# Conditioned transformer block with expert adapter and Gram-Schmidt subspace projection

A Trainium2 kernel in raw Bass, and a series of changes to it. Each change is traced through the code, then its result is given.

A set-up block builds masks, embeddings and modulation terms. A second block then orthonormalises the `R` = 32 rows of U and V, held in `uv`, and runs the down projection of `x` in `NST` = 16 steps beside it. For each row the tensor engine writes the products with `uv` into both banks of `ps_o`; the scalar engine sums the squares of one, GPSIMD takes the square root, and the vector engine updates `uv`. Counting semaphores order these engines: `gs_row`, `gs_sq`, `gs_norm`, `gs_dve` and `gs_go` for the rows, and `x_in`, `dn_tr`, `dn_xt`, `dn_mm` and `dn_act` for the projection. A last block pipelines the front, attention, post and rear stages of the layer over rounds.

## The inputs

The reference program's inputs, by name, type and shape:

~~~text
x: float32 [128, 64, 256]
itok_B_0_15: int32 [128]
itok_B_34_63: int32 [128]
fside_Bx16xSxS_0: float32 [128, 16, 64, 64]
condB_theta: float32 [128]
condB_phi: float32 [128]
condB_safetyscore: float32 [128]
mask_Bx1xSxS_bk0: bool [128, 1, 64, 64]
L0_cond_down_W: float32 [64, 256]
L0_cond_down_b: float32 [64]
L0_cond_up_W: float32 [256, 64]
L0_cond_up_b: float32 [256]
L0_cond_expert_W: float32 [16, 64, 64]
L0_cond_expert_b: float32 [16, 64]
L0_cond_domain_emb: float32 [16, 64]
L0_cond_ln_gamma: float32 [256]
L0_cond_ln_beta: float32 [256]
L1_cond_W_ada: float32 [256, 512]
L1_cond_b_ada: float32 [512]
L1_cond_Wq: float32 [256, 256]
L1_cond_bq: float32 [256]
L1_cond_Wk: float32 [256, 256]
L1_cond_bk: float32 [256]
L1_cond_Wv: float32 [256, 256]
L1_cond_bv: float32 [256]
L1_cond_Wo: float32 [256, 256]
L1_cond_bo: float32 [256]
L1_cond_W1: float32 [256, 1024]
L1_cond_b1: float32 [1024]
L1_cond_W2: float32 [1024, 256]
L1_cond_b2: float32 [256]
L1_cond_g2: float32 [256]
L1_cond_beta2: float32 [256]
L3_cond_U: float32 [256, 32]
L3_cond_V: float32 [256, 32]
L3_cond_safety_bias: float32 [256]
L3_cond_gate_w1: float32 [64, 256]
L3_cond_gate_b1: float32 [64]
L3_cond_gate_w2: float32 [1, 64]
L3_cond_gate_b2: float32 [1]
L3_cond_resp_w: float32 [256, 32]
L3_cond_resp_b: float32 [256]
~~~

## The kernel

This version passes the check below. Parts that the changes do not touch are left out, as marked.

~~~python
from contextlib import ExitStack
import numpy as np
import concourse.bass as bass
from concourse import mybir
ALU = mybir.AluOpType
ACT = mybir.ActivationFunctionType
AX = mybir.AxisListType.X
F32 = mybir.dt.float32
BF16 = mybir.dt.bfloat16
I32 = mybir.dt.int32
U8 = mybir.dt.uint8
P = 128
B, S, D = 128, 64, 256
H, DH = 16, 16
A = 64
E = 16
F = 1024
R = 32
KC = D // P
FC = F // P
TILE_B = P // S
NT = B // TILE_B
ST = 4
NST = NT // ST
STB = ST * TILE_B
N = ST * P
SLOTS = 4
GRP = 4
VW = DH + 1
LN_EPS = 1e-5
GS_EPS = 1e-8
MASKED = -1e30
TWO_PI = (6.28125, 1.93500518798828125e-3, 3.0199159819567e-7)
PI_IN = 3.1415925
COLS = {}
# ... lines 36 to 41 left out
NCOL = _at
# ... lines 43 to 45 left out
    def at(self, step, rnd):
        return rnd * self.per + (self.steps.index(step) + 1)
# ... lines 48 to 53 left out
def build(nc, a, out):
    ctx = ExitStack()
    with ctx:
        def sb(name, shape, dt=F32):
            return ctx.enter_context(nc.sbuf_tensor(name, shape, dt))
        def sem(name):
            return ctx.enter_context(nc.semaphore(name))
        ps_s = ctx.enter_context(nc.psum_tensor("ps_s", [P, 2, 512], F32))
        ps_o = ctx.enter_context(nc.psum_tensor("ps_o", [P, 2, 512], F32))
        ps_l = ctx.enter_context(nc.psum_tensor("ps_l", [P, 4, 512], F32))
# ... lines 64 to 94 left out
        uv = gs.enter_context(nc.sbuf_tensor("uv", [2 * R, D], F32))
        vcopy = gs.enter_context(nc.sbuf_tensor("vcopy", [R, D], F32))
        basis_t = gs.enter_context(nc.sbuf_tensor("basis_t", [P, KC, D], F32))
        basis_r = gs.enter_context(nc.sbuf_tensor("basis_r", [P, KC, R], F32))
        gmask = gs.enter_context(nc.sbuf_tensor("gmask", [2 * R, P], F32))
        rmod = gs.enter_context(nc.sbuf_tensor("rmod", [2 * R, 1], F32))
        cnt = gs.enter_context(nc.sbuf_tensor("cnt", [2 * R, 1], F32))
        halfs = gs.enter_context(nc.sbuf_tensor("halfs", [2 * R, 1], F32))
        gseps = gs.enter_context(nc.sbuf_tensor("gseps", [2 * R, 1], F32))
        scr = ExitStack()
        with scr, nc.Block() as block:
            def tmp(name, shape, dt=F32):
                return scr.enter_context(nc.sbuf_tensor(name, shape, dt))
            loaded = scr.enter_context(nc.semaphore("loaded"))
            made = scr.enter_context(nc.semaphore("made"))
            dchain = scr.enter_context(nc.semaphore("dchain"))
            pchain = scr.enter_context(nc.semaphore("pchain"))
            achain = scr.enter_context(nc.semaphore("achain"))
            tchain = scr.enter_context(nc.semaphore("tchain"))
# ... lines 114 to 131 left out
            LOADS = 0
# ... lines 133 to 143 left out
            LOADS = 16 * len(loads)
            @block.sync
            def _(sp):
                for dst, src in loads:
                    sp.dma_start(dst, src).then_inc(loaded, 16)
            @block.gpsimd
            def _(pool):
                n = [0]
                def link(ins):
                    n[0] += 1
                    ins.then_inc(pchain, 1)
                    pool.wait_ge(pchain, n[0])
                link(nc.gpsimd.memset(ident[:], 0.0))
                link(nc.gpsimd.affine_select(out=ident[:], in_=ident[:], compare_op=ALU.not_equal, fill=1.0, base=0,
                                             pattern=[[-1, P]], channel_multiplier=1))
                link(nc.gpsimd.tensor_copy(ident16[:], ident[:]))
                link(nc.gpsimd.tensor_copy(fold[0:S, :], ident[0:S, 0:S]))
                link(nc.gpsimd.tensor_copy(fold[S:P, :], ident[S:P, S:P]))
                link(nc.gpsimd.memset(gmask[:], 0.0))
                link(nc.gpsimd.memset(gmask[0:R, 0:R], 1.0))
                link(nc.gpsimd.memset(gmask[R:2 * R, R:2 * R], 1.0))
                link(nc.gpsimd.iota(rmod[0:R, :], pattern=[[0, 1]], base=0, channel_multiplier=1,
                                    allow_small_or_imprecise_dtypes=True))
                link(nc.gpsimd.iota(rmod[R:2 * R, :], pattern=[[0, 1]], base=0, channel_multiplier=1,
                                    allow_small_or_imprecise_dtypes=True))
                link(nc.gpsimd.iota(oi[0:A, :], pattern=[[0, 1]], base=0, channel_multiplier=1,
                                    allow_small_or_imprecise_dtypes=True))
                link(nc.gpsimd.iota(oi[A:P, :], pattern=[[0, 1]], base=0, channel_multiplier=1,
                                    allow_small_or_imprecise_dtypes=True))
                link(nc.gpsimd.iota(eno[:], pattern=[[0, 1]], base=0, channel_multiplier=1,
                                    allow_small_or_imprecise_dtypes=True))
                link(nc.gpsimd.memset(cnt[:], 0.0))
                link(nc.gpsimd.memset(neghalf[:], -0.5))
                link(nc.gpsimd.memset(eps[:], LN_EPS))
                link(nc.gpsimd.memset(gseps[:], GS_EPS))
                nc.gpsimd.memset(halfs[:], 0.5).then_inc(made, 1)
            @block.tensor
            def _(pe):
                pe.wait_ge(loaded, LOADS)
                pe.wait_ge(made, 1)
                pe.wait_ge(dchain, D_EMB)
                for m in range(2 * KC):
                    for k in range(KC):
                        last = nc.tensor.matmul(ps_l[:, 0, m * B:(m + 1) * B], wada[:, k, m * P:(m + 1) * P], emb[:, k, :],
                                                start=(k == 0), stop=(k == KC - 1))
                last.then_inc(tchain, 1)
                hot = erf_[:].rearrange("e t (j h) -> e t j h", h=TILE_B)
                for h in range(TILE_B):
                    for t in range(2):
                        last = nc.tensor.matmul(ps_l[h * A:(h + 1) * A, 1, 0:NT], etab[:, t, :], hot[:, t, :, h],
                                                start=(t == 0), stop=(t == 1))
                last.then_inc(tchain, 1)
            @block.scalar
            def _(act):
                act.wait_ge(dchain, D_RED)
                nc.scalar.activation(sc[:, 0], red[:], ACT.Sin).then_inc(achain, 1)
                nc.scalar.activation(sc[:, 1], kf[:], ACT.Sin).then_inc(achain, 1)
                act.wait_ge(achain, 2)
                nc.scalar.activation(th[:], sc[:, :, 0, :], ACT.Tanh, scale=0.5).then_inc(achain, 1)
                nc.scalar.activation(modh[:], tokf[:, 2, :], ACT.Tanh, scale=0.5).then_inc(achain, 1)
            @block.vector
            def _(dve):
                n = [0]
                def link(ins):
                    n[0] += 1
                    ins.then_inc(dchain, 1)
                    dve.wait_ge(dchain, n[0])
                v = nc.vector
                dve.wait_ge(loaded, LOADS)
                dve.wait_ge(made, 1)
                link(v.tensor_scalar(maskneg[:], mask8[:], MASKED, None, ALU.mult))
                link(v.tensor_copy(ang[:, 0, :], ti[:]))
                link(v.tensor_scalar(ang[:, 0, :], ang[:, 0, :], 40.0, cols[:, COLS["freq"]], ALU.mult, ALU.mult))
                link(v.memset(ang[:, 1:3, NT:B], 0.0))
                link(v.tensor_copy(ang[:, 1:3, 0:NT], tokf[:, 0:2, :]))
                link(v.tensor_scalar(kf[:], ang[:], 1.0 / (2.0 * np.pi), None, ALU.mult))
                link(v.tensor_copy(ki[:], kf[:]))
                link(v.tensor_copy(kf[:], ki[:]))
                src = ang
                for part in TWO_PI:
                    link(v.scalar_tensor_tensor(red[:], kf[:], -part, src[:], ALU.mult, ALU.add))
                    src = red
                link(v.tensor_scalar(red[:], red[:], PI_IN, -PI_IN, ALU.min, ALU.max))
                link(v.scalar_tensor_tensor(kf[:], red[:], -1.0, red[:], ALU.mult, ALU.max))
                link(v.tensor_scalar(kf[:], kf[:], -1.0, float(np.pi / 2), ALU.mult, ALU.add))
                assert n[0] == D_RED, n[0]
                dve.wait_ge(achain, 4)
                link(v.tensor_scalar(th[:], th[:], 0.5, 0.5, ALU.mult, ALU.add))
                link(v.tensor_tensor(emb[:], th[:], sc[:, :, 0, :], ALU.mult))
                link(v.tensor_scalar(modh[:], modh[:], 0.25, 0.25, ALU.mult, ALU.add))
                for j, ang_no in ((0, 1), (2, 2)):
                    for q in range(2):
                        link(v.tensor_copy(rot_c[:, :, j + q], sc[:, 1, ang_no, 0:NT]))
                        link(v.tensor_scalar(rot_s[:, :, j + q], sc[:, 0, ang_no, 0:NT], 1.0 if q == 0 else -1.0, None, ALU.mult))
                link(v.tensor_copy(idf[:, 0, :], idi[:]))
                link(v.tensor_scalar(idf[:, 1, :], idf[:, 0, :], 0.0, None, ALU.is_ge))
                link(v.tensor_scalar(idf[:, 2, :], idf[:, 0, :], float(E - 1), None, ALU.is_le))
                link(v.tensor_tensor(idf[:, 1, :], idf[:, 1, :], idf[:, 2, :], ALU.mult))
                link(v.tensor_scalar(idf[:, 0, :], idf[:, 0, :], 0.0, float(E), ALU.max, ALU.min))
                link(v.tensor_scalar(idf[:, 0, :], idf[:, 0, :], float(-E), None, ALU.add))
                link(v.tensor_tensor(idf[:, 0, :], idf[:, 0, :], idf[:, 1, :], ALU.mult))
                link(v.tensor_scalar(idf[:, 0, :], idf[:, 0, :], float(E), float(A), ALU.add, ALU.mult))
                link(v.tensor_scalar(gidx[:], idf[:, 0, :], oi[:], None, ALU.add))
                link(v.tensor_copy(erf_[:, 2, :], eri[:]))
                link(v.tensor_scalar(erf_[:, 0, :], erf_[:, 2, :], eno[:], None, ALU.is_equal))
                link(v.tensor_scalar(erf_[:, 2, :], erf_[:, 2, :], 0.0, float(E - 1), ALU.max, ALU.min))
                link(v.tensor_scalar(erf_[:, 1, :], erf_[:, 2, :], eno[:], None, ALU.is_equal))
                assert n[0] == D_EMB, n[0]
                link(v.tensor_scalar(tanh_b1[:], cols[:, COLS["b1"]], 0.851, None, ALU.mult))
                link(v.tensor_scalar(half_b1[:], cols[:, COLS["b1"]], 0.5, None, ALU.mult))
                link(v.tensor_scalar(half_gb2[:], cols[:, COLS["gate_b2"]], 0.5, None, ALU.mult))
                link(v.tensor_scalar(cols[:, COLS["bq"]], cols[:, COLS["bq"]], 0.25, None, ALU.mult))
                dve.wait_ge(tchain, 2)
                for k in range(KC):
                    link(v.tensor_scalar(scale1[:, k, :], ps_l[:, 0, k * B:(k + 1) * B],
                                         cols[:, COLS["b_scale"].start + k:COLS["b_scale"].start + k + 1], 1.0, ALU.add, ALU.add))
                    link(v.tensor_scalar(shift[:, k, :], ps_l[:, 0, (KC + k) * B:(KC + k + 1) * B],
                                         cols[:, COLS["b_shift"].start + k:COLS["b_shift"].start + k + 1], None, ALU.add))
                link(v.tensor_copy(bias_e[:], ps_l[:, 1, 0:NT]))
        with gs, ExitStack() as scr, nc.Block() as block:
            sel_e = scr.enter_context(nc.sbuf_tensor("sel_e", [2 * R, 1], F32))
            later = scr.enter_context(nc.sbuf_tensor("later", [2 * R, 1], F32))
            sel = scr.enter_context(nc.sbuf_tensor("sel", [2 * R, 2, P], F32))
            sq = scr.enter_context(nc.sbuf_tensor("sq", [2 * R, D], F32))
            pr = scr.enter_context(nc.sbuf_tensor("pr", [2 * R, D], F32))
            g = scr.enter_context(nc.sbuf_tensor("g", [2 * R, 12], F32))
            gs_row = scr.enter_context(nc.semaphore("gs_row"))
            gs_go = scr.enter_context(nc.semaphore("gs_go"))
            gs_sq = scr.enter_context(nc.semaphore("gs_sq"))
            gs_norm = scr.enter_context(nc.semaphore("gs_norm"))
            gs_dve = scr.enter_context(nc.semaphore("gs_dve"))
            gs_mm = scr.enter_context(nc.semaphore("gs_mm"))
            gs_end = scr.enter_context(nc.semaphore("gs_end"))
            GSS = R // NST
            assert GSS == KC
            xta = scr.enter_context(nc.sbuf_tensor("xta", [P, 2, KC, N], F32))
            x_in = [scr.enter_context(nc.semaphore(f"dn_x{b}")) for b in range(2)]
            dn_tr = scr.enter_context(nc.semaphore("dn_tr"))
            dn_xt = scr.enter_context(nc.semaphore("dn_xt"))
            dn_mm = scr.enter_context(nc.semaphore("dn_mm"))
            dn_act = scr.enter_context(nc.semaphore("dn_act"))
            @block.sync
            def _(sp):
                for b in range(2):
                    sp.dma_start(xin[:, b], a["x"][b]).then_inc(x_in[b], 16)
                with sp.Fori(1, NST // 2) as t:
                    for b in range(2):
                        sp.wait_ge(dn_tr, t * (2 * KC) + (b - 1) * KC)
                        sp.dma_start(xin[:, b], a["x"][bass.ds(t * 2 + b, 1)].rearrange("o p i d -> (o p) i d")).then_inc(x_in[b], 16)
            @block.tensor
            def _(pe):
                def rows_out(i, q):
                    pe.wait_ge(gs_go, i + 1)
                    nc.tensor.matmul(ps_o[:, 1, 0:D], sel[:, q, :], uv[:], start=True, stop=True).then_inc(gs_row, 1)
                    nc.tensor.matmul(ps_o[:, 0, 0:D], sel[:, q, :], uv[:], start=True, stop=True).then_inc(gs_row, 1)
                with pe.Fori(0, NST // 2) as t:
                    for b in range(2):
                        s = t * 2 + b
                        rows_out(s * GSS, 0)
                        pe.wait_ge(x_in[b], (t + 1) * 16)
                        for k in range(KC):
                            for i in range(ST):
                                last = nc.tensor.transpose(ps_s[:, k, i * P:(i + 1) * P] if b == 0 else ps_l[:, 2 + k, i * P:(i + 1) * P],
                                                           xin[:, b, i, k * P:(k + 1) * P], ident[:])
                            last.then_inc(dn_tr, 1)
                        rows_out(s * GSS + 1, 1)
                        pe.wait_ge(dn_xt, (s + 1) * KC)
                        pe.wait_ge(dn_act, t * 2 + 1)
                        ps = ps_l[:, b]
                        for h in range(TILE_B):
                            for k in range(KC):
                                xv = xta[:, b, k].rearrange("p (i h q) -> p i h q", i=ST, h=TILE_B)
                                last = nc.tensor.matmul(ps[h * A:(h + 1) * A, 0:ST * S], wdown[:, k, :], xv[:, :, h, :],
                                                        start=(k == 0), stop=(k == KC - 1))
                        last.then_inc(dn_mm, 1)
                pe.wait_ge(gs_end, 3)
                for m in range(KC):
                    nc.tensor.matmul(ps_s[:, 0, m * R:(m + 1) * R], vcopy[:, m * P:(m + 1) * P], uv[0:R, 0:R],
                                     start=True, stop=True)
                for m in range(KC):
                    last = nc.tensor.matmul(ps_s[:, 1, m * D:(m + 1) * D], vcopy[:, m * P:(m + 1) * P], uv[0:R, :],
                                            start=True, stop=True)
                last.then_inc(gs_mm, 1)
                pe.wait_ge(gs_end, 5)
                for m in range(KC):
                    for k in range(KC):
                        last = nc.tensor.matmul(ps_o[:, 0, m * R:(m + 1) * R], basis_t[:, k, m * P:(m + 1) * P],
                                                basis_r[:, k, :], start=(k == 0), stop=(k == KC - 1))
                last.then_inc(gs_mm, 1)
            @block.vector
            def _(dve):
                v = nc.vector
                def pick(q, base):
                    v.tensor_scalar(sel_e[:], rmod[:], cnt[:], None, ALU.is_equal).then_inc(gs_dve, 1)
                    dve.wait_ge(gs_dve, base + 1)
                    v.tensor_scalar(sel[:, q, :], gmask[:], sel_e[:], None, ALU.mult).then_inc(gs_dve, 1)
                pick(0, 0)
                dve.wait_ge(gs_dve, 2)
                v.tensor_scalar(sel_e[:], sel_e[:], 1.0, None, ALU.mult).then_inc(gs_go, 1)
                with dve.Fori(0, NST // 2) as t:
                    for b in range(2):
                        s = t * 2 + b
                        for q in range(GSS):
                            i = s * GSS + q
                            base = i * GSD + 2
                            v.tensor_scalar(later[:], rmod[:], cnt[:], None, ALU.is_gt).then_inc(gs_dve, 1)
                            v.tensor_scalar(cnt[:], cnt[:], 1.0, None, ALU.add).then_inc(gs_dve, 1)
                            dve.wait_ge(gs_dve, base + 2)
                            pick(1 - q, base + 2)
                            if q == 1:
                                for k in range(KC):
                                    dve.wait_ge(dn_tr, s * KC + (k + 1))
                                    v.tensor_copy(xta[:, b, k, :], ps_s[:, k, :] if b == 0 else ps_l[:, 2 + k, :]).then_inc(dn_xt, 1)
                            dve.wait_ge(gs_row, i * 2 + 2)
                            v.tensor_tensor(pr[:], ps_o[0:2 * R, 0, 0:D], uv[:], ALU.mult).then_inc(gs_dve, 1)
                            dve.wait_ge(gs_dve, base + 5)
                            v.reduce_sum(g[:, 3:4], pr[:], axis=AX).then_inc(gs_dve, 1)
                            dve.wait_ge(gs_dve, base + 6)
                            v.tensor_scalar(g[:, 5:6], g[:, 3:4], later[:], -1.0, ALU.mult, ALU.mult).then_inc(gs_dve, 1)
                            dve.wait_ge(gs_norm, i * 2 + 2)
                            v.reciprocal(g[:, 4:5], g[:, 2:3]).then_inc(gs_dve, 1)
                            dve.wait_ge(gs_dve, base + 8)
                            v.tensor_scalar(g[:, 6:7], g[:, 5:6], g[:, 4:5], g[:, 4:5], ALU.mult, ALU.mult).then_inc(gs_dve, 1)
                            dve.wait_ge(gs_dve, base + 9)
                            v.scalar_tensor_tensor(uv[:], ps_o[0:2 * R, 0, 0:D], g[:, 6:7], uv[:], ALU.mult, ALU.add).then_inc(gs_go, 1)
                            dve.wait_ge(gs_go, i + 2)
                dve.wait_ge(gs_norm, 2 * R + 2)
                v.reciprocal(g[:, 11:12], g[:, 10:11]).then_inc(gs_end, 1)
                dve.wait_ge(gs_end, 1)
                v.tensor_scalar(uv[:], uv[:], g[:, 11:12], None, ALU.mult).then_inc(gs_end, 1)
                dve.wait_ge(gs_end, 2)
                v.tensor_copy(vcopy[:], uv[R:2 * R, :]).then_inc(gs_end, 1)
                dve.wait_ge(gs_mm, 1)
                v.tensor_copy(basis_r[:], ps_s[:, 0, 0:KC * R].rearrange("p (k r) -> p k r", k=KC)).then_inc(gs_end, 1)
                v.tensor_copy(basis_t[:], ps_s[:, 1, :].rearrange("p (k d) -> p k d", k=KC)).then_inc(gs_end, 1)
                dve.wait_ge(gs_mm, 2)
                v.tensor_copy(basis_p[:], ps_o[:, 0, 0:KC * R].rearrange("p (k r) -> p k r", k=KC)).then_inc(gs_end, 1)
                dve.wait_ge(gs_end, 6)
            @block.scalar
            def _(act):
                nc.scalar.activation(spare[:, 0:1], cols[:, COLS["down_b"]], ACT.Gelu).then_inc(dn_act, 1)
                with act.Fori(0, NST // 2) as t:
                    for b in range(2):
                        s = t * 2 + b
                        for q in range(GSS):
                            act.wait_ge(gs_row, (s * GSS + q) * 2 + 1)
                            nc.scalar.activation(sq[:], ps_o[0:2 * R, 1, 0:D], ACT.Square, accum_out=g[:, 0:1]).then_inc(gs_sq, 1)
                            if q == GSS - 1:
                                act.wait_ge(dn_mm, s + 1)
                                nc.scalar.activation(gel[:, bass.ds(s, 1), :], ps_l[:, b:b + 1, 0:ST * S], ACT.Gelu,
                                                     bias=cols[:, COLS["down_b"]]).then_inc(dn_act, 1)
                act.wait_ge(gs_go, R + 1)
                nc.scalar.activation(sq[:], uv[:], ACT.Square, accum_out=g[:, 8:9]).then_inc(gs_sq, 1)
            @block.gpsimd
            def _(pool):
                with pool.Fori(0, R) as i:
                    pool.wait_ge(gs_sq, i + 1)
                    nc.gpsimd.tensor_tensor(g[:, 1:2], g[:, 0:1], halfs[:], ALU.pow).then_inc(gs_norm, 1)
                    pool.wait_ge(gs_norm, i * 2 + 1)
                    nc.gpsimd.tensor_tensor(g[:, 2:3], g[:, 1:2], gseps[:], ALU.add).then_inc(gs_norm, 1)
                pool.wait_ge(gs_sq, R + 1)
                nc.gpsimd.tensor_tensor(g[:, 9:10], g[:, 8:9], halfs[:], ALU.pow).then_inc(gs_norm, 1)
                pool.wait_ge(gs_norm, 2 * R + 1)
                nc.gpsimd.tensor_tensor(g[:, 10:11], g[:, 9:10], gseps[:], ALU.add).then_inc(gs_norm, 1)
# ... lines 408 to 414 left out
        xres = sb("xres", [P, KC, N])
        qtok = sb("qtok", [P, ST, H, TILE_B, DH])
        ktok = sb("ktok", [P, ST, H, TILE_B, DH])
        qbd = sb("qbd", [P, ST, SLOTS, P])
        kbd = sb("kbd", [P, ST, SLOTS, GRP, S])
        vbd = sb("vbd", [P, ST, H // 2, TILE_B, 2, VW])
        ptr = sb("ptr", [P, 2, H // 2, P])
        ctok = sb("ctok", [P, ST, D])
# ... lines 423 to 445 left out
        T = range(ST)
# ... lines 447 to 487 left out
        def _(sp):
            def bias_load(i, tile):
                sp.dma_start(fs[i][:], a["fside"][bass.ds(tile, 1)].rearrange("o p h k -> (o p) h k")).then_inc(f_in[i], 16)
            def x_load(s):
                sp.dma_start(xin[:, 0], a["x"][bass.ds(s, 1)].rearrange("o p i d -> (o p) i d")).then_inc(x_in, 16)
            def rnd(j, front, att_next, rear):
                if front:
                    sp.wait_ge(front_dve.sem, front_dve.at("up1", j))
                    x_load(j + 1)
                for i in T:
                    if att_next:
                        sp.wait_ge(att_pe.sem, att_pe.at(f"tb{i}", j))
                        bias_load(i, (j + 1) * ST + i)
                if rear:
                    store(j - 2)
            def store(s):
                sp.wait_ge(rear_dve.sem, rear_dve.at("resp1", s))
                sp.dma_start(out[bass.ds(s, 1)].rearrange("o p i d -> (o p) i d"), ob).then_inc(o_out, 16)
            x_load(0)
            for i in T:
                bias_load(i, i)
            rnd(0, True, True, False)
            rnd(1, True, True, False)
            with sp.Fori(2, NST - 1) as j:
                rnd(j, True, True, True)
            rnd(NST - 1, False, False, True)
            rnd(NST, False, False, True)
            store(NST - 1)
            sp.wait_ge(o_out, 16 * (NST + 1))
        @block.tensor
        def _(pe):
# ... lines 519 to 527 left out
            BACK = {id(front_dve): 1, id(front_act): 1, id(att_act): 0, id(post_dve): -1, id(post_act): -1,
# ... lines 529 to 575 left out
            def expert(s, j):
# ... lines 577 to 584 left out
                last.then_inc(*front_pe.step("ex"))
            def up(s, j):
                pe.wait_ge(front_dve.sem, front_dve.at("ex", s))
                for b in range(2):
                    ps = bank(f"up{b}", front_dve, f"up{b}", s, j)
                    for i in range(2):
                        last = mm(ps[:, i * D:(i + 1) * D], eh[:, 2 * b + i, :], wup[:], start=True, stop=True)
                    last.then_inc(*front_pe.step(f"up{b}"))
            def x_by_feature(s, j):
                pe.wait_ge(front_dve.sem, front_dve.at("norm1", s))
# ... lines 595 to 678 left out
            def response(s, j):
                for b in range(2):
# ... lines 681 to 685 left out
                    last.then_inc(*rear_pe.step(f"resp{b}"))
            def rnd(j, front, att, post, rear):
                f, p, r = j + 1, j - 1, j - 2
                for b, (done, step, back) in user.items():
# ... lines 690 to 740 left out
        def _(dve):
            v = nc.vector
            def softmax(i, s):
                dve.wait_ge(att_pe.sem, att_pe.at(f"sc{i}", s))
                dve.wait_ge(f_in[i], (s + 1) * 16)
                flat = fs[i][:].rearrange("p h k -> p (h k)")
                v.tensor_tensor(flat, ps_s[:].rearrange("p b n -> p (b n)"), flat, ALU.add).then_inc(*att_dve.step(f"add{i}"))
                dve.wait_ge(att_dve.sem, att_dve.at(f"add{i}", s))
                v.reduce_max(mx[:, i, :], fs[i][:], axis=AX).then_inc(*att_dve.step(f"max{i}"))
# ... lines 750 to 765 left out
            def expert(s):
                dve.wait_ge(front_pe.sem, front_pe.at("ex", s))
                for h in range(TILE_B):
                    r = slice(h * A, (h + 1) * A)
                    last = v.tensor_tensor(eh[r, :, h * S:(h + 1) * S], rb("ex")[r, 0:ST * S].rearrange("p (i q) -> p i q", i=ST),
                                           bias_e[r, bass.ds(s * ST, ST)].unsqueeze(2).to_broadcast([A, ST, S]), ALU.add)
                last.then_inc(*front_dve.step("ex"))
            def up(s):
                dve.wait_ge(fetch_pool.sem, fetch_pool.at("upb", s))
                for b in range(2):
                    dve.wait_ge(front_pe.sem, front_pe.at(f"up{b}", s))
                    v.tensor_tensor(tok[:, 2 * b:2 * b + 2, :], rb(f"up{b}").rearrange("p (i d) -> p i d", i=2),
                                    xin[:, 0, 2 * b:2 * b + 2, :], ALU.add).then_inc(*front_dve.step(f"up{b}"))
            def stats(src, st, mv, done, n, s, need):
                dve.wait_ge(*need)
# ... lines 781 to 788 left out
            def norm(src, mv, rs, done, n, pool, s):
                dve.wait_ge(pool.sem, pool.at(f"rstd{n}", s))
                for i in T:
                    last = v.tensor_scalar(src[:, i, :], src[:, i, :], mv[:, i, 0:1], rs[:, i:i + 1], ALU.subtract, ALU.mult)
                last.then_inc(*done.step(f"norm{n}"))
# ... lines 794 to 799 left out
            def values(s):
                for b in range(2):
                    dve.wait_ge(front_pe.sem, front_pe.at(f"v{b}", s))
                    ps = rb(f"v{b}").rearrange("p (i m t w) -> p i m t w", i=2, t=2, w=DH)
                    for h in range(TILE_B):
                        for t in range(2):
                            last = v.tensor_copy(vbd[t * S:(t + 1) * S, 2 * b:2 * b + 2, :, h, t, 0:DH], ps[h * S:(h + 1) * S, :, :, t, :])
                    last.then_inc(*front_dve.step(f"v{b}"))
            def queries(s):
                for i in T:
                    dve.wait_ge(front_pe.sem, front_pe.at(f"qt{i}", s))
                    v.scalar_tensor_tensor(qbd[:, i].rearrange("p s (h q) -> p (s h) q", h=TILE_B),
                                           rb(f"qt{i}").rearrange("p (s q) -> p s q", q=S), 0.25,
                                           cols[:, COLS["bq"]].unsqueeze(2).to_broadcast([P, 2 * SLOTS, S]),
# ... lines 814 to 853 left out
            def pool(s):
                dve.wait_ge(rear_act.sem, rear_act.at("x2t1", s))
                v.reduce_sum(pooled[:], x2t[:].rearrange("p k (b q) -> p k b q", q=S), axis=AX).then_inc(*rear_dve.step("pool"))
            def hidden(s):
                dve.wait_ge(rear_act.sem, rear_act.at("h1", s))
                v.tensor_copy(h1x, h1[:].unsqueeze(2).to_broadcast([A, STB, S])).then_inc(*rear_dve.step("h1x"))
# ... lines 860 to 868 left out
                    for i in range(2):
                        t = 2 * b + i
                        last = v.scalar_tensor_tensor(ob[:, t, :], rb(f"resp{b}")[:, i * D:(i + 1) * D], stren[:, t:t + 1], x2[:, t, :],
                                                      ALU.mult, ALU.add)
                    last.then_inc(*rear_dve.step(f"resp{b}"))
            def rnd(j, front, att, post, rear):
                f, p, r = j + 1, j - 1, j - 2
                if rear: rotate(r)
                if post: out_proj(p)
                if att: softmax(0, j)
                if front: expert(f)
                if att: softmax(1, j)
                if front: up(f)
                if rear: pool(r)
                if post:
                    stats(ptok, pst, pmv, post_dve, "", p, (post_act.sem, post_act.at("y1", p)))
                if post: norm(ptok, pmv, prs[:, 1], post_dve, "", post_pool, p)
                if rear: hidden(r)
                if att: softmax(2, j)
                if post: h_t(p)
                if front: stats(tok, fst[:, 0], fmv[:, 0], front_dve, 0, f, (front_dve.sem, front_dve.at("up1", f)))
                if att: context(0, j)
                if rear:
                    strength(r)
                    response(r)
                if att: softmax(3, j)
                if front: norm(tok, fmv[:, 0], frs[:, 0, 1], front_dve, 0, front_pool, f)
                if att: context(1, j)
                if post: ff(range(0, 4), p)
                if front:
                    stats(tok, fst[:, 1], fmv[:, 1], front_dve, 1, f, (front_pool.sem, front_pool.at("beta", f)))
                    norm(tok, fmv[:, 1], frs[:, 1, 1], front_dve, 1, front_pool, f)
                if post: ff(range(4, 6), p)
                if att: context(2, j)
                if front: modulate(f)
                if post: ff(range(6, FC), p)
                if att: context(3, j)
                if post: ff2(0, p)
                if front:
                    values(f)
                    queries(f)
                    keys(0, f)
                if post: ff2(1, p)
                if front: keys(1, f)
            v.memset(eh[:], 0.0).then_inc(zeroed, 1)
            v.memset(ob[:, 0, 0:1], 0.0).then_inc(o_out, 16)
# ... lines 915 to 919 left out
            dve.wait_ge(zeroed, 4)
            for h in range(TILE_B):
                for t in range(2):
                    last = v.memset(vbd[t * S:(t + 1) * S, :, :, h, t, DH:VW], 1.0)
# ... lines 924 to 933 left out
        @block.scalar
        def _(act):
            fn = nc.scalar.activation
            def exp(i, s):
                act.wait_ge(att_pool.sem, att_pool.at(f"sub{i}", s))
                fn(fs[i][:], fs[i][:], ACT.Exp).then_inc(*att_act.step(f"exp{i}"))
            def probs(i, s):
                for b, n in ((0, "ta"), (1, "tb")):
                    act.wait_ge(att_pe.sem, att_pe.at(f"{n}{i}", s))
                    fn(ptr[:, i % 2, b * 4:(b + 1) * 4, :].rearrange("p m q -> p (m q)"), rb(f"{n}{i}"), ACT.Copy).then_inc(*att_act.step(f"{n}{i}"))
            def context_t(s):
                for c in range(KC):
                    act.wait_ge(att_pe.sem, att_pe.at(f"ct{c}", s))
                    fn(ctx_t[:, c, :], rb(f"ct{c}"), ACT.Identity, bias=col("bv", c)).then_inc(*att_act.step(f"ct{c}"))
            def tokens(name, dst, s):
                for b in range(2):
                    act.wait_ge(front_pe.sem, front_pe.at(f"{name}{b}", s))
                    for h in range(TILE_B):
                        r = slice(h * S, (h + 1) * S)
                        last = fn(dst[r, 2 * b:2 * b + 2, :, h, :], rb(f"{name}{b}")[r, :].rearrange("p (i n w) -> p i n w", i=2, w=DH), ACT.Copy)
                    last.then_inc(*front_act.step(f"{name}{b}"))
            def y(s):
                for b in range(2):
                    act.wait_ge(post_pe.sem, post_pe.at(f"yr{b}", s))
                    fn(ptok[:, 2 * b:2 * b + 2, :], rb(f"yr{b}").rearrange("p (i d) -> p i d", i=2), ACT.Copy).then_inc(*post_act.step(f"y{b}"))
            def ff(fr, s):
                for f in fr:
                    act.wait_ge(post_pe.sem, post_pe.at(f"w1_{f}", s))
                    if f >= 2:
                        act.wait_ge(post_dve.sem, post_dve.at(f"ff{f - 2}", s))
                    fn(tz[:, f % 2, 0, :], rb(f"w1_{f}"), ACT.Tanh, bias=tanh_b1[:, f:f + 1], scale=0.851)
                    fn(tz[:, f % 2, 1, :], rb(f"w1_{f}"), ACT.Identity, bias=half_b1[:, f:f + 1], scale=0.5).then_inc(*post_act.step(f"w1_{f}"))
            def x2_t(s):
                for c in range(KC):
                    act.wait_ge(rear_pe.sem, rear_pe.at(f"x2r{c}", s))
                    fn(x2t[:, c, :], rb(f"x2r{c}"), ACT.Copy).then_inc(*rear_act.step(f"x2t{c}"))
            def gate1(s):
                act.wait_ge(rear_pe.sem, rear_pe.at("proj", s))
                fn(pj[0:R, :], rb("proj")[0:R, :], ACT.Copy).then_inc(*rear_act.step("pj"))
                act.wait_ge(rear_pe.sem, rear_pe.at("g1", s))
                fn(h1[:], rb("g1")[0:A, 0:STB], ACT.Relu, bias=cols[0:A, COLS["gate_b1"]], scale=1.0 / S).then_inc(*rear_act.step("h1"))
            def gate2(s):
                act.wait_ge(rear_pe.sem, rear_pe.at("g2", s))
                fn(gt[:], rb("g2")[:, 0:ST], ACT.Tanh, bias=half_gb2[:], scale=0.5).then_inc(*rear_act.step("g2"))
            def rnd(j, front, att, post, rear):
                f, p, r = j + 1, j - 1, j - 2
                if post: y(p)
# ... lines 981 to 990 left out
                if att: context_t(j)
            act.wait_ge(zeroed, 6)
            rnd(-1, True, False, False, False)
            rnd(0, True, True, False, False)
            rnd(1, True, True, True, False)
            with act.Fori(2, NST - 1) as j:
                rnd(j, True, True, True, True)
            rnd(NST - 1, False, True, True, True)
# ... lines 999 to 1001 left out
        def _(pool):
# ... lines 1003 to 1030 left out
            def shifts(s):
                for c in range(KC):
                    pool.wait_ge(front_dve.sem, front_dve.at(f"xs{c}", s))
                    xv = xt[:, c, :].rearrange("p (b q) -> p b q", b=STB)
                    gp.tensor_tensor(xv, xv, shift[:, c, bass.ds(s * STB, STB)].unsqueeze(2).to_broadcast([P, STB, S]),
                                     ALU.add).then_inc(*front_pool.step(f"sh{c}"))
            def sub(i, s):
# ... lines 1038 to 1045 left out
            def x2_sum(s):
                pool.wait_ge(rear_dve.sem, rear_dve.at("rot1", s))
                gp.tensor_tensor(x2[:], x2[:], swp, ALU.add).then_inc(*rear_pool.step("x2"))
            def rnd(j, front, att, post, rear, fetch=True):
                f, p, r = j + 1, j - 1, j - 2
                if rear: x2_sum(r)
                if att: sub(0, j)
                if att: sub(1, j)
                if post: rstd(pmv, prs, post_dve, post_pool, "", p)
                if att: residual(j); sub(2, j)
                if fetch: gather(f + 1)
                if front: rstd(fmv[:, 0], frs[:, 0], front_dve, front_pool, 0, f)
                if att: sub(3, j)
                if front:
                    affine(f)
                    rstd(fmv[:, 1], frs[:, 1], front_dve, front_pool, 1, f)
                    shifts(f)
                if fetch: up_bias(f + 1)
            gather(0)
            up_bias(0)
            rnd(-1, True, False, False, False)
            rnd(0, True, True, False, False)
            rnd(1, True, True, True, False)
            with pool.Fori(2, NST - 2) as j:
                rnd(j, True, True, True, True)
            rnd(NST - 2, True, True, True, True, fetch=False)
            rnd(NST - 1, False, True, True, True, fetch=False)
            rnd(NST, False, False, True, True, fetch=False)
            rnd(NST + 1, False, False, False, True, fetch=False)
D_RED = 14
D_EMB = 38
GSD = 9
def kernel(x, itok_B_0_15, itok_B_34_63, fside_Bx16xSxS_0, condB_theta, condB_phi, condB_safetyscore, mask_Bx1xSxS_bk0,
           L0_cond_down_W, L0_cond_down_b, L0_cond_up_W, L0_cond_up_b, L0_cond_expert_W, L0_cond_expert_b,
           L0_cond_domain_emb, L0_cond_ln_gamma, L0_cond_ln_beta, L1_cond_W_ada, L1_cond_b_ada, L1_cond_Wq, L1_cond_bq,
           L1_cond_Wk, L1_cond_bk, L1_cond_Wv, L1_cond_bv, L1_cond_Wo, L1_cond_bo, L1_cond_W1, L1_cond_b1, L1_cond_W2,
           L1_cond_b2, L1_cond_g2, L1_cond_beta2, L3_cond_U, L3_cond_V, L3_cond_safety_bias, L3_cond_gate_w1,
           L3_cond_gate_b1, L3_cond_gate_w2, L3_cond_gate_b2, L3_cond_resp_w, L3_cond_resp_b):
    import concourse.bacc as bacc
    from concourse.bass_utils import run_bass_kernel_spmd
    f32 = np.float32
    arr = lambda t: np.asarray(t)
    slots = np.arange(H).reshape(SLOTS, GRP)
    n_of = np.empty((SLOTS, GRP), int)
# ... lines 1090 to 1095 left out
    def by_slot(vec):
        v = arr(vec).astype(f32)[qk_cols].reshape(SLOTS, GRP, 1, DH)
        return np.broadcast_to(v, (SLOTS, GRP, TILE_B, DH)).transpose(1, 2, 3, 0).reshape(P, SLOTS)
    def chunks(vec):
        return arr(vec).reshape(-1, P).T
    def padded(vec):
        c = np.zeros((P, 1), f32)
        c[:len(vec), 0] = vec
        return c
    bq = np.zeros((GRP, TILE_B, DH, SLOTS, TILE_B), f32)
    bq_rows = by_slot(L1_cond_bq).reshape(GRP, TILE_B, DH, SLOTS)
    for h in range(TILE_B):
        bq[:, h, :, :, h] = bq_rows[:, h]
    half = D // 2
    freq = np.exp(np.arange(half, dtype=f32) * f32(-np.log(10000.0) / (half - 1))).astype(f32)
    parts = {
# ... lines 1112 to 1114 left out
        "gate_b1": padded(arr(L3_cond_gate_b1)), "down_b": np.tile(arr(L0_cond_down_b), TILE_B)[:, None],
        "gate_b2": np.broadcast_to(arr(L3_cond_gate_b2)[None], (P, 1)), "freq": freq[:, None],
        "gate_w2": padded(arr(L3_cond_gate_w2)[0]),
    }
    by_tile = lambda t: np.repeat(arr(t).reshape(NT, TILE_B), S, axis=1).T
    data = {
        "x": arr(x).reshape(NST, ST, P, D).transpose(0, 2, 1, 3),
        "fside": arr(fside_Bx16xSxS_0).reshape(NT, TILE_B, H, S, S).transpose(0, 1, 3, 2, 4).reshape(NT, P, H, S),
        "mask": arr(mask_Bx1xSxS_bk0).reshape(NT, P, S).transpose(1, 0, 2),
        "tstep": np.broadcast_to(arr(itok_B_34_63)[None], (P, B)),
# ... lines 1125 to 1128 left out
        "expert_w": np.concatenate([arr(L0_cond_expert_W).transpose(0, 2, 1).reshape(E * A, A), np.eye(A, dtype=f32)]),
        "wdown": arr(L0_cond_down_W).T, "wup": arr(L0_cond_up_W).T,
        "rows": np.broadcast_to(np.stack([arr(L0_cond_ln_gamma), arr(L0_cond_ln_beta), arr(L0_cond_up_b)])[None], (P, 3, D)),
        "wada": arr(L1_cond_W_ada),
# ... lines 1133 to 1135 left out
        "resp": np.concatenate([arr(L3_cond_resp_w).T, arr(L3_cond_resp_b)[None], arr(L3_cond_safety_bias)[None]]),
        "uv": np.concatenate([arr(L3_cond_U).T, arr(L3_cond_V).T]),
        "cols": np.concatenate([parts[n] for n in COLS], 1),
    }
    nc = bacc.Bacc("TRN2", target_bir_lowering=False, num_devices=1)
    arrays, args = {}, {}
    for name, t in data.items():
        t = np.ascontiguousarray(t)
        arrays[f"in_{name}"] = t
        args[name] = nc.dram_tensor(f"in_{name}", t.shape, mybir.dt.from_np(t.dtype), kind="ExternalInput").ap()
    out = nc.dram_tensor("out_0", (NST, P, ST, D), F32, kind="ExternalOutput").ap()
# ... lines 1147 to 1151 left out
~~~

## The check

Each version is built for the chip and then run in the instruction-level simulator with its race detector on. The run must end, and the outputs must be finite and agree with the reference within bounds. A version can fail by a data race (a PSUM bank conflict among them), a semaphore race, a deadlock, NaN or inf, wrong values, a read of memory that it has not written, or a refusal by the build. The simulator fills memory that was never written with NaN and refuses most reads of bytes that still belong to an earlier tile.

## Change 1, to the kernel above

~~~diff
--- before.py
+++ after.py
@@ -299,23 +299,27 @@
                 with pe.Fori(0, NST // 2) as t:
                     for b in range(2):
                         s = t * 2 + b
-                        rows_out(s * GSS, 0)
                         pe.wait_ge(x_in[b], (t + 1) * 16)
                         for k in range(KC):
                             for i in range(ST):
                                 last = nc.tensor.transpose(ps_s[:, k, i * P:(i + 1) * P] if b == 0 else ps_l[:, 2 + k, i * P:(i + 1) * P],
                                                            xin[:, b, i, k * P:(k + 1) * P], ident[:])
                             last.then_inc(dn_tr, 1)
-                        rows_out(s * GSS + 1, 1)
-                        pe.wait_ge(dn_xt, (s + 1) * KC)
-                        pe.wait_ge(dn_act, t * 2 + 1)
-                        ps = ps_l[:, b]
-                        for h in range(TILE_B):
-                            for k in range(KC):
-                                xv = xta[:, b, k].rearrange("p (i h q) -> p i h q", i=ST, h=TILE_B)
-                                last = nc.tensor.matmul(ps[h * A:(h + 1) * A, 0:ST * S], wdown[:, k, :], xv[:, :, h, :],
-                                                        start=(k == 0), stop=(k == KC - 1))
-                        last.then_inc(dn_mm, 1)
+                        for q in range(GSS):
+                            i = s * GSS + q
+                            pe.wait_ge(gs_go, i + 1)
+                            nc.tensor.matmul(ps_o[:, 1, 0:D], sel[:, q, :], uv[:], start=True, stop=True).then_inc(gs_row, 1)
+                            nc.tensor.matmul(ps_o[:, 0, 0:D], sel[:, q, :], uv[:], start=True, stop=True).then_inc(gs_row, 1)
+                            if q == GSS - 1:
+                                pe.wait_ge(dn_xt, (s + 1) * KC)
+                                pe.wait_ge(dn_act, t * 2 + 1)
+                                ps = ps_l[:, b]
+                                for h in range(TILE_B):
+                                    for k in range(KC):
+                                        xv = xta[:, b, k].rearrange("p (i h q) -> p i h q", i=ST, h=TILE_B)
+                                        last = nc.tensor.matmul(ps[h * A:(h + 1) * A, 0:ST * S], wdown[:, k, :], xv[:, :, h, :],
+                                                                start=(k == 0), stop=(k == KC - 1))
+                                last.then_inc(dn_mm, 1)
                 pe.wait_ge(gs_end, 3)
                 for m in range(KC):
                     nc.tensor.matmul(ps_s[:, 0, m * R:(m + 1) * R], vcopy[:, m * P:(m + 1) * P], uv[0:R, 0:R],
~~~

The change moves the transposes of `xin` ahead of the first row's matmuls in each step and writes `rows_out` inline as a loop over `q`. Two things are to be checked: whether the copies into `xta` have finished reading the `ps_s` and `ps_l` banks before transposes overwrite them, and whether the waits on `x_in`, `gs_go`, `dn_tr` and `dn_xt` form no cycle.

With s = 2t + b, transposes fill `ps_s[:, k, ...]` for b = 0 and `ps_l[:, 2 + k, ...]` for b = 1, so a pair of banks returns every second step. Before leaving step s - 1 the tensor engine passes `pe.wait_ge(dn_xt, (s + 1) * KC)` with that step's value, 2s, which includes both copies of step s - 2. The copies of step s into `xta[:, b]` wait for that step's `dn_tr`. Those transposes follow the projection matmuls of step s - 2, and the Trainium skill's TensorE page states that MATMULs complete in program order.

The load for step s needs `dn_tr` at (s - 1) * 2, reached by step s - 2. Row 2s needs `gs_go` at 2s + 1, from row 2s - 1, whose copies need `dn_tr` at 2s, reached in step s - 1. The copies inside row 2s + 1 need 2s + 1 and 2s + 2, now raised before either row's matmuls. They stand ahead of that row's `gs_row` wait, and the `dn_xt` wait stands behind that row's matmuls. Every wait points to earlier work, and `gs_row` still rises by two per row.

Verdict: it passes the check.

Result: the version passed the check.

## Change 2, on top of change 1

~~~diff
--- before.py
+++ after.py
@@ -299,6 +299,7 @@
                 with pe.Fori(0, NST // 2) as t:
                     for b in range(2):
                         s = t * 2 + b
+                        rows_out(s * GSS, 0)
                         pe.wait_ge(x_in[b], (t + 1) * 16)
                         for k in range(KC):
                             for i in range(ST):
~~~

The change adds a call of `rows_out(s * GSS, 0)` ahead of the transposes, while the inline loop over `q` stays. Two things are to be checked: whether the increments of `gs_row` per row match the counts that the vector and scalar engines wait for, and whether every read of `ps_o` is ordered against the matmuls that write it.

The vector engine waits for `gs_row` at `i * 2 + 2` and the scalar engine at `(s * GSS + q) * 2 + 1`, so both count two increments per row, four per step. The tensor engine now issues three pairs per step: `rows_out(s * GSS, 0)`, then q = 0 and q = 1 of the inline loop. That is six, and row 1's square, waiting for 3, is released by a matmul of row 0.

In step 0, `rows_out` passes `gs_go` at 1, writes `ps_o[:, 1, 0:D]` and raises `gs_row` to 1. The scalar engine's `ACT.Square` of row 0 then reads that bank. The tensor engine goes on through eight transposes to q = 0, where `pe.wait_ge(gs_go, i + 1)` again asks for 1, which already stands. It writes `ps_o[:, 1, 0:D]` a second time with no wait on the reader.

The Trainium skill's PSUM page forbids two engines in one bank and quadrant at once, reads included; both cover partitions 0 to 63. This comes before the miscount acts, since that same matmul's completion raises `gs_row` to 3.

Verdict: it fails with a data race.

Result: the version failed with a data race.

~~~text
PsumBankConflict: PSUM bank conflict (core 0): PE WRITE(ps_o) and the earlier Activation READ(ps_o) both use PSUM bank 3, partitions 0-31, and nothing orders them: the earlier instruction is Activation instruction #6 and engine PE is only synchronized with Activation instructions through #4. Two engines may not access one 2048-byte PSUM bank within the same 32-partition quadrant at the same time, reads included and whether or not their bytes overlap (here partitions 0-63 on Activation and 0-127 on PE): the bank is one single-ported RAM per partition and the hardware does not arbitrate. On trn2 the NEFF runs to completion and NRT reports TRAINIUM_NC_ERROR_TYPE_PSUM_COLLISION (NRT_EXEC_COMPLETED_WITH_ERR, code 1004), a colliding read can return corrupted data and a colliding Activation or DVE write is mostly dropped; measured for every pairing of a PE write, an Activation read or write and a DVE read or write in one block, clean across quadrants and across banks. Order the two with a semaphore wait, or put them on different banks. (neuron-cc's scheduler fences such pairs, in a pass concourse does not run; Tile serializes the accesses to each PSUM bank.)
[cut]
~~~

## Change 3, on top of change 1

This one passes the check and is taken as given; later changes start from it.

~~~diff
--- before.py
+++ after.py
@@ -292,10 +292,6 @@
                         sp.dma_start(xin[:, b], a["x"][bass.ds(t * 2 + b, 1)].rearrange("o p i d -> (o p) i d")).then_inc(x_in[b], 16)
             @block.tensor
             def _(pe):
-                def rows_out(i, q):
-                    pe.wait_ge(gs_go, i + 1)
-                    nc.tensor.matmul(ps_o[:, 1, 0:D], sel[:, q, :], uv[:], start=True, stop=True).then_inc(gs_row, 1)
-                    nc.tensor.matmul(ps_o[:, 0, 0:D], sel[:, q, :], uv[:], start=True, stop=True).then_inc(gs_row, 1)
                 with pe.Fori(0, NST // 2) as t:
                     for b in range(2):
                         s = t * 2 + b
@@ -354,10 +350,6 @@
                             v.tensor_scalar(cnt[:], cnt[:], 1.0, None, ALU.add).then_inc(gs_dve, 1)
                             dve.wait_ge(gs_dve, base + 2)
                             pick(1 - q, base + 2)
-                            if q == 1:
-                                for k in range(KC):
-                                    dve.wait_ge(dn_tr, s * KC + (k + 1))
-                                    v.tensor_copy(xta[:, b, k, :], ps_s[:, k, :] if b == 0 else ps_l[:, 2 + k, :]).then_inc(dn_xt, 1)
                             dve.wait_ge(gs_row, i * 2 + 2)
                             v.tensor_tensor(pr[:], ps_o[0:2 * R, 0, 0:D], uv[:], ALU.mult).then_inc(gs_dve, 1)
                             dve.wait_ge(gs_dve, base + 5)
@@ -369,8 +361,11 @@
                             dve.wait_ge(gs_dve, base + 8)
                             v.tensor_scalar(g[:, 6:7], g[:, 5:6], g[:, 4:5], g[:, 4:5], ALU.mult, ALU.mult).then_inc(gs_dve, 1)
                             dve.wait_ge(gs_dve, base + 9)
-                            v.scalar_tensor_tensor(uv[:], ps_o[0:2 * R, 0, 0:D], g[:, 6:7], uv[:], ALU.mult, ALU.add).then_inc(gs_go, 1)
-                            dve.wait_ge(gs_go, i + 2)
+                            v.scalar_tensor_tensor(uv[:], ps_o[0:2 * R, 0, 0:D], g[:, 6:7], uv[:], ALU.mult, ALU.add).then_inc(gs_dve, 1)
+                            dve.wait_ge(gs_dve, base + 10)
+                            v.memset(g[:, 7:8], 0.0).then_inc(gs_go, 1)
+                            dve.wait_ge(dn_tr, s * KC + (q + 1))
+                            nc.vector.tensor_copy(xta[:, b, q, :], ps_s[:, q, :] if b == 0 else ps_l[:, 2 + q, :]).then_inc(dn_xt, 1)
                 dve.wait_ge(gs_norm, 2 * R + 2)
                 v.reciprocal(g[:, 11:12], g[:, 10:11]).then_inc(gs_end, 1)
                 dve.wait_ge(gs_end, 1)
@@ -396,7 +391,7 @@
                                 act.wait_ge(dn_mm, s + 1)
                                 nc.scalar.activation(gel[:, bass.ds(s, 1), :], ps_l[:, b:b + 1, 0:ST * S], ACT.Gelu,
                                                      bias=cols[:, COLS["down_b"]]).then_inc(dn_act, 1)
-                act.wait_ge(gs_go, R + 1)
+                act.wait_ge(gs_dve, R * GSD + 2)
                 nc.scalar.activation(sq[:], uv[:], ACT.Square, accum_out=g[:, 8:9]).then_inc(gs_sq, 1)
             @block.gpsimd
             def _(pool):
@@ -882,10 +877,10 @@
                 if att: softmax(0, j)
                 if front: expert(f)
                 if att: softmax(1, j)
-                if front: up(f)
                 if rear: pool(r)
                 if post:
                     stats(ptok, pst, pmv, post_dve, "", p, (post_act.sem, post_act.at("y1", p)))
+                if front: up(f)
                 if post: norm(ptok, pmv, prs[:, 1], post_dve, "", post_pool, p)
                 if rear: hidden(r)
                 if att: softmax(2, j)
@@ -1078,7 +1073,7 @@
             rnd(NST + 1, False, False, False, True, fetch=False)
 D_RED = 14
 D_EMB = 38
-GSD = 9
+GSD = 10
 def kernel(x, itok_B_0_15, itok_B_34_63, fside_Bx16xSxS_0, condB_theta, condB_phi, condB_safetyscore, mask_Bx1xSxS_bk0,
            L0_cond_down_W, L0_cond_down_b, L0_cond_up_W, L0_cond_up_b, L0_cond_expert_W, L0_cond_expert_b,
            L0_cond_domain_emb, L0_cond_ln_gamma, L0_cond_ln_beta, L1_cond_W_ada, L1_cond_b_ada, L1_cond_Wq, L1_cond_bq,
~~~

## Change 4, on top of change 3

~~~diff
--- before.py
+++ after.py
@@ -391,7 +391,7 @@
                                 act.wait_ge(dn_mm, s + 1)
                                 nc.scalar.activation(gel[:, bass.ds(s, 1), :], ps_l[:, b:b + 1, 0:ST * S], ACT.Gelu,
                                                      bias=cols[:, COLS["down_b"]]).then_inc(dn_act, 1)
-                act.wait_ge(gs_dve, R * GSD + 2)
+                act.wait_ge(gs_go, R + 1)
                 nc.scalar.activation(sq[:], uv[:], ACT.Square, accum_out=g[:, 8:9]).then_inc(gs_sq, 1)
             @block.gpsimd
             def _(pool):
~~~

The change makes the scalar engine wait for `gs_go` at `R + 1`, instead of `gs_dve` at `R * GSD + 2`, before its last `ACT.Square` over `uv`. Two things are to be checked: whether the memset of `g[:, 7:8]` that raises `gs_go` runs only after the `uv` write has completed, and whether `gs_go` reaches exactly `R + 1` with the last row.

Each row raises `gs_dve` ten times: `later`, `cnt`, two in `pick`, `pr`, the `reduce_sum`, `g[:, 5:6]`, the reciprocal, `g[:, 6:7]` and the write of `uv`. For i = 31, `base` is 31 * 10 + 2 = 312. `dve.wait_ge(gs_dve, base + 10)` asks for 322, which is every increment so far, the write of `uv` included. The `v.memset(g[:, 7:8], 0.0)` behind that wait starts only when `uv` has landed, and its column is neither `g[:, 8:9]` nor one that is read.

`gs_go` is raised once by the scaling of `sel_e` before the loop and once per row by the memset. The loop makes 8 * 2 * 2 = 32 rows, so the total is 33 = `R + 1`, reached only with the last memset.

The scalar engine first needs `dn_mm` at 16 for its last `ACT.Gelu`. That follows the last `xta` copies, which the vector engine issues before it waits for `gs_norm` at 2 * R + 2. No circle closes, and the `ACT.Square` reads the finished `uv`.

Verdict: it passes the check.

Result: the version passed the check.
